# A change to a kernel

A Trainium2 kernel in raw Bass. Each change is traced through the code before it is run; then its result is given, and at the end why.

## The inputs

From the reference program:

~~~python
kernel_name = 'mk_conv_seq_d2_conv_nhwc256_87b617'
~~~

The reference program's inputs, by name, type and shape:

~~~text
x: float32 [4, 64, 64, 256]
L0_conv_norm_g: float32 [256]
L0_conv_norm_b: float32 [256]
L0_conv_in_proj_W: float32 [256, 768]
L0_conv_fwd_xproj_W: float32 [384, 64]
L0_conv_fwd_dt_W: float32 [48, 384]
L0_conv_fwd_dt_b: float32 [384]
L0_conv_fwd_A_log: float32 [384, 8]
L0_conv_fwd_D: float32 [384]
L0_conv_bwd_xproj_W: float32 [384, 64]
L0_conv_bwd_dt_W: float32 [48, 384]
L0_conv_bwd_dt_b: float32 [384]
L0_conv_bwd_A_log: float32 [384, 8]
L0_conv_bwd_D: float32 [384]
L0_conv_dw_kernel: float32 [3, 3, 1, 384]
L0_conv_pw_W: float32 [384, 384]
L0_conv_gate: float32 [384]
L0_conv_out_W: float32 [384, 256]
L0_conv_norm2_g: float32 [256]
L0_conv_norm2_b: float32 [256]
L0_conv_fuse_W1: float32 [256, 512]
L0_conv_fuse_b1: float32 [512]
L0_conv_fuse_W2: float32 [512, 256]
L0_conv_fuse_b2: float32 [256]
L1_conv_Wf: float32 [256, 32]
L1_conv_bf: float32 [32]
L1_conv_Wg: float32 [256, 32]
L1_conv_bg: float32 [32]
L1_conv_Wh: float32 [256, 256]
L1_conv_bh: float32 [256]
L1_conv_Wo: float32 [256, 256]
L1_conv_bo: float32 [256]
L1_conv_gamma: float32 [1]
~~~

## The kernel

This version passes the check below. Parts that the changes do not touch are left out, as marked.

~~~python
from contextlib import ExitStack
import concourse.bass as bass
from concourse import mybir
ALU = mybir.AluOpType
ACT = mybir.ActivationFunctionType
AX = mybir.AxisListType
F32 = mybir.dt.float32
F32R = mybir.dt.float32r
P = 128
B, H, W, C = 4, 64, 64, 256
INNER = 384
STATES = 8
# ... lines 13 to 16 left out
CB = INNER // P
TOK = 512
TILES = B * H * W // TOK
PER_IMAGE = H * W // TOK
ROWS = TOK // W
T = 4
# ... lines 23 to 45 left out
CHAINS = 2 * STATES
STATE_BANK_BEFORE = {0: 12 - CHAINS, 1: 15 - CHAINS, 2: 14 - CHAINS, 15: 13}
PIECES = 3
# ... lines 49 to 55 left out
def jobs(front, offsets, begun):
    skip = "bc" if begun else "ab"
    return [step[:5] if step.startswith("conv") else step for step, at in map(target, PE_ORDER)
            if is_back(step) != front and at in offsets and not (step.startswith("conv") and step[-1] in skip)]
NEXT_JOBS, OWN_JOBS, FRONT_JOBS = (jobs(True, at, False) for at in ((1,), (0,), (0, 1)))
BACK_JOBS = jobs(False, (-1,), False)
FRONT_BANKS, BACK_BANKS, STATE_BANKS = 3, 2, 3
# ... lines 63 to 65 left out
OWN_AT = (STATES - 1, STATES)
# ... lines 67 to 69 left out
def slot_ops(q):
    ops = []
    for i in range(4):
        ops.append((q, FIRST_HALF[i]))
        if q > 0 and i < 3:
            ops.append((q - 1, SECOND_HALF[i]))
    if q - 1 in OWN_AT:
        ops[ops.index((q - 1, "z3"))] = (q - 1, "m3")
        ops.append((q - 1, "z3"))
# ... lines 79 to 83 left out
def part_of_slot(q, j):
    ops = slot_ops(q)
    cut = [len(ops) * i // PIECES for i in range(PIECES + 1)]
# ... lines 87 to 114 left out
    before = begun_in(it - 1) if exact(it) else begun_in(it)
# ... lines 116 to 134 left out
    for step, n in counts:
# ... lines 136 to 142 left out
def layer0(nc, keep, x, w, f_d, g_d, v_d, xres_d):
    ctx = ExitStack()
    with ctx:
        def sb(name, shape, dt=F32):
            return ctx.enter_context(nc.sbuf_tensor(name, shape, dt))
        def sem(name):
            return ctx.enter_context(nc.semaphore(name))
# ... lines 150 to 153 left out
        in_w = over("in_w", "keys_max", 0, [KB, 2 * INNER])
        xproj_w = over("xproj_w", "values_high", 7680, [KB, P])
        dt_w = over("dt_w", "values_low", 6144, [INNER])
        pw_w = over("pw_w", "values_low", 7040, [CB, INNER])
# ... lines 158 to 166 left out
        at = iter(range(n_cols))
        g1_c, b1_c, g2_c, b2_c = ([next(at) for _ in range(KB)] for _ in range(4))
        df_c, db_c, gate_c = ([next(at) for _ in range(CB)] for _ in range(3))
        fb1_c = [next(at) for _ in range(4)]
        bh_c = [next(at) for _ in range(KB)]
        mix = sb("mix", [P, 4, CB])
        diag = sb("mix_diag", [P, 2, CB, P])
        fg_bias = sb("fg_bias", [P, 1])
        in_bias = sb("in_bias", [P, 2 * CB])
        proj_bias = sb("proj_bias", [P, 1])
        mixed_bias = sb("mixed_bias", [P, CB])
        halo_bias = sb("halo_bias", [P, CB, 2 * TILES])
        eps = sb("eps", [P, 1])
        rates = over("rates", "values_high", 0, [2, STATES, INNER])
        bias_row = sb("bias_row", [64 + RANK, 2 * INNER + C], F32R)
        dtb_row = bias_row[:, 0:2 * INNER].rearrange("p (d c) -> p d c", d=2)
        b2_row = bias_row[:, 2 * INNER:]
        two = sb("two", [64 + RANK, P], F32R)
        taps = sb("taps", [P, CB, 9])
        edge = sb("edge", [P, 2 * TILES])
# ... lines 187 to 193 stand in the diff
        xp = sb("xp", [P, 2, CB, ROWS + 2, W + 2])
        proj_sb = over("proj_sb", "values_low", 6528, [TOK])
        bc = over("bc", "values_high", 7936, [2, T, 2, 2 * STATES])
        bcm = sb("bcm", [P, 2, 2, 2, STATES])
        direct = sb("direct", [P, 2, 2, 2, 1])
        dt = over("dt", "values_low", 0, [2, 2, T, INNER])
        x_win = over("x_win", "values_high", 6144, [T, INNER])
        u = over("u", "keys", 0, [2, T, INNER])
        q_sb = sb("q_sb", [P, CB, TOK])
        gel = sb("gel", [P, CB, TOK])
        dec = sb("dec", [P, RING, T - 1, INNER])
        y_tok = sb("y_tok", [P, 2, T, INNER])
        y_ch = sb("y_ch", [P, CB, TOK])
        conv_sb = y_ch
# ... lines 208 to 214 stand in the diff
        hid = sb("hid", [P, 2 * KB, TOK])
        h2 = hid[:, 0:2, :].rearrange("p i (t c) -> p (i t) c", t=2)
        v_st = hid[:, :, :].bitcast(F32R).rearrange("p (i t) c -> p i t c", i=2)
        fg_hi = sb("fg_hi", [P, TOK], F32R)
        fg_lo = sb("fg_lo", [P, TOK], F32R)
# ... lines 220 to 225 stand in the diff
        taps_ok = sem("taps_ok")
        bias_ok = sem("bias_ok")
        bias_raw = dt[0:66, 0, 0, 0:3, :].rearrange("p t c -> p (t c)")[:, 0:2 * INNER + C]
        x_tok = x.rearrange("b (j wr dr) (wc dc) c -> (b j) dr dc wr wc c", wr=ROWS // 2, dr=2, dc=2)
        x_row = x.rearrange("b h w c -> (b h) w c")
        def load_front(sp, f):
            for t in range(T):
                sp.dma_start(xf[:, t, :], x_tok[f, t // 2, t % 2]).then_inc(x_loaded, 16)
            above = 0 if f == 0 else ROWS * f - 1
            below = B * H - 1 if f == TILES - 1 else ROWS * f + ROWS
            sp.dma_start(xf[0:W, T, :], x_row[above]).then_inc(x_loaded, 16)
            sp.dma_start(xf[W:P, T, :], x_row[below]).then_inc(x_loaded, 16)
        def load_back(sp, g):
            for t in range(T):
                sp.dma_start(xb[:, t, :], x_tok[g, t // 2, t % 2]).then_inc(xb_loaded, 16)
        def state(q):
            return psS[q % STATE_BANKS if q < CHAINS - 1 else 1][:, 0:INNER]
        stats1_ok = sem("stats1_ok")
        std1_ok, std2_ok = sem("std1_ok"), sem("std2_ok")
        log1_ok, log2_ok = sem("log1_ok"), sem("log2_ok")
        norm1_ok, norm2_ok = sem("norm1_ok"), sem("norm2_ok")
        front_full = sem("front_full")
        front_out = sem("front_out")
        rates_ok = sem("rates_ok")
        u_mul = sem("u_mul")
        arg_ok = sem("arg_ok")
        acc_ok = sem("acc_ok")
        direct_ok = sem("direct_ok")
        own_ok = sem("own_ok")
        exp_ok = sem("exp_ok")
        state_ok = sem("state_ok")
        stats2_ok = sem("stats2_ok")
        back_full = sem("back_full")
        back_dve = sem("back_dve")
        back_act = sem("back_act")
        fg_high = sem("fg_high")
        v_high = sem("v_high")
        fg_stored = sem("fg_stored")
        v_stored = sem("v_stored")
        res_stored = sem("res_stored")
        apart = sem("apart")
# ... lines 267 to 274 left out
        def steps(order, k, part):
            here = {"front": (1,), "noback": (0, 1), "all": (-1, 0, 1), "tail": (-1, 0), "back": (-1,)}[part]
# ... lines 277 to 279 left out
        def iterations(body):
            body(-1, 1, "front")
# ... lines 282 to 285 left out
            body(TILES, 0, "back")
        block = ctx.enter_context(nc.Block())
        @block.sync
        def _(sp):
# ... lines 290 to 305 left out
            def body(k, par, part):
                g = k - 1
                if part in ("all", "front", "noback") and not (exact(k) and k + 2 > TILES - 1):
# ... lines 309 to 312 left out
                if part == "back":
                    load_next_values()
                if part in ("all", "tail", "back"):
                    sp.wait_ge(back_dve, emptied(g, "w21")[1])
                    sp.dma_start(xres_d[g], xb[:, :, :]).then_inc(res_stored, 16)
                    sp.wait_ge(back_dve, emptied(g, "fg0")[1])
                    for dst, r0, parts in ((f_d, 0, (fg_hi, fg_hi, fg_lo)), (g_d, CK, (fg_hi, fg_lo, fg_hi))):
                        for i, src in enumerate(parts):
                            sp.dma_start(dst[g, i * CK:(i + 1) * CK, :],
                                         src[r0:r0 + CK, :].bitcast(F32)).then_inc(fg_stored, 16)
# ... lines 323 to 334 left out
        def _(pe):
            def turn(out, in_):
                return pe.transpose(out, in_, ident[:, :])
            def front(step, f, par):
# ... lines 339 to 345 left out
                if n is not None and not (kind == "conv" and step[-1] in "bc"):
                    pe.wait_ge(front_out, n)
                if kind == "xnt":
                    if i == "0":
                        pe.wait_ge(norm1_ok, f + 1)
                    for t in range(T):
                        mm = turn(bank[:, t * P:(t + 1) * P], xf[:, t, int(i) * P:int(i) * P + P])
                elif kind == "xnth":
                    for kb in range(KB):
                        mm = turn(bank[:, kb * P:(kb + 1) * P], xf[:, T, kb * P:(kb + 1) * P])
                elif kind in ("inx", "z", "proj"):
                    if kind == "inx":
                        cb, dr = int(i) // 2, int(i) % 2
                        outs, src = bank[:, 0:TOK // 2 + W], xnt[:, :, dr, :]
                        wts = in_w[:, :, cb * P:(cb + 1) * P]
                    else:
                        outs = bank[:, :].rearrange("p (h n) -> p h n", h=2)
                        src = xnt[:, :, :, 0:TOK // 2]
                        c0 = INNER + int(i or 0) * P
# ... lines 365 to 367 left out
                    for kb in range(KB):
                        mm = pe.matmul(outs, wts[:, kb, :], src[:, kb], start=kb == 0, stop=kb == KB - 1)
# ... lines 370 to 401 left out
                elif step.startswith("dt"):
# ... lines 403 to 411 left out
                    for d in range(2):
                        r0 = 64 * d
                        pe.matmul(banks[d][:, 0:INNER], proj_sb[r0:r0 + RANK, t * P:(t + 1) * P],
                                  dt_w[r0:r0 + RANK, :], start=True, stop=False)
                    for d in range(2):
                        r0 = 64 * d
                        mm = pe.matmul(banks[d][:, 0:INNER], two[r0:r0 + RANK, :], dtb_row[r0:r0 + RANK, d, :],
# ... lines 419 to 426 left out
            def back(step, g, par):
# ... lines 428 to 437 left out
                if kind == "yt":
                    pe.wait_ge(front_out, front_job(g, f"pw{i}"))
                    pe.matmul(bank[:, :], diag[:, 0, i, :], gel[:, i, :], start=True, stop=False)
                    for dr in range(2):
                        src = xp[:, par, i, 1 + dr:dr + ROWS:2, 1:W + 1].rearrange("p wr (wc dc) -> p dc wr wc", dc=2)
                        pe.matmul(bank[:, dr * 256:(dr + 1) * 256], diag[:, 1, i, :], src, start=False, stop=False)
# ... lines 444 to 457 left out
                elif kind == "h2t":
                    if i == 0:
                        pe.wait_ge(norm2_ok, g + 1)
# ... lines 461 to 477 left out
                elif kind == "x1t":
                    if i == 0:
                        pe.wait_ge(back_dve, emptied(g, "w21")[1])
                    for t in range(T):
                        mm = turn(bank[:, t * P:(t + 1) * P], xb[:, t, i * P:(i + 1) * P])
# ... lines 483 to 507 left out
            def body(k, par, part):
                for step, tile, at in steps(PE_ORDER, k, part):
                    if part == "back":
                        for r in EARLY_PE.get(step, []):
                            early_max(r)
                    if is_back(step):
                        back(step, tile, 1 - par)
                    else:
                        front(step, tile, 1 - par if at == 1 else par)
            iterations(body)
        @block.scalar
        def _(act):
            tables = []
            def table(name):
                if tables[-1:] != [name]:
                    act.preload_act_table_set(name)
                    tables.append(name)
            def front(step, f, par):
                if f == 0 and step in ("ln1_std", "ln1_norm"):
                    return
                if step == "ln1_std":
                    table("natural_log_exp_and_others")
                    act.wait_ge(stats1_ok, 3 * f + 2)
                    nc.scalar.activation(std1[:, :, :], mv1[:, :, 1:2], ACT.Ln, bias=eps[:, :]).then_inc(log1_ok, 1)
                    act.wait_ge(log1_ok, f + 1)
                    nc.scalar.activation(std1[:, :, :], std1[:, :, :], ACT.Exp, scale=-0.5).then_inc(std1_ok, 1)
                    return
                if step == "ln1_norm":
                    act.wait_ge(stats1_ok, 3 * f + 3)
                    for i in range(T + 1):
                        last = nc.scalar.activation(xf[:, i, :], xf[:, i, :], ACT.Identity, scale=std1[:, i, :],
                                                    bias=shift1[:, i, :])
                    last.then_inc(norm1_ok, 1)
# ... lines 541 to 548 left out
                if job in ("xnt0", "xnt1"):
                    last = nc.scalar.activation(xnt[:, int(job[-1]), :, 0:TOK // 2],
                                                bank[:, :].rearrange("p (h n) -> p h n", h=2), ACT.Copy)
                elif job == "xnth":
                    last = nc.scalar.activation(xnt[:, :, :, TOK // 2:], bank[:, 0:KB * P].rearrange(
                        "p (kb h n) -> p kb h n", kb=KB, h=2), ACT.Copy)
                elif job.startswith("inx"):
                    cb, dr = int(job[-1]) // 2, int(job[-1]) % 2
                    nc.scalar.activation(x_ch[:, cb, dr * 256:(dr + 1) * 256], bank[:, 0:TOK // 2], ACT.Identity,
                                         scale=mix[:, 0, cb:cb + 1], bias=mixed_bias[:, cb:cb + 1])
                    if job == "inx0" and f > 1:
                        act.wait_ge(back_full, back_job(f - 2, "yt2"))
                    dst = xp[:, par, cb, 1 + dr:dr + ROWS:2, 1:W + 1].rearrange("p wr (wc dc) -> p dc wr wc", dc=2)
                    nc.scalar.activation(dst, bank[:, 0:TOK // 2].rearrange(
                        "p (dc wr wc) -> p dc wr wc", dc=2, wr=ROWS // 2), ACT.Identity, bias=in_bias[:, cb:cb + 1])
                    last = nc.scalar.activation(xp[:, par, cb, dr * (ROWS + 1), 1:W + 1], bank[:, TOK // 2:TOK // 2 + W],
                                                ACT.Identity, scale=edge[:, bass.ds(2 * f + dr, 1)],
                                                bias=halo_bias[:, cb, bass.ds(2 * f + dr, 1)])
                elif job == "proj":
                    last = nc.scalar.activation(proj_sb[:, :], bank[:, :], ACT.Identity, bias=proj_bias[:, :])
                elif job == "bct":
# ... lines 570 to 575 stand in the diff
                        src = bank[:, :].rearrange("p (wr dr wc dc) -> p dr dc wr wc", dr=2, dc=2, wr=ROWS // 2)
                        last = nc.scalar.activation(
                            conv_sb[:, int(job[-1]), dr * 256:(dr + 1) * 256].rearrange(
                                "p (dc wr wc) -> p dc wr wc", dc=2, wr=ROWS // 2), src[:, dr], ACT.Copy)
                elif job.startswith("dt"):
                    d, t = "fb".index(job[2]), int(job[3])
                    if t == 0 and f == 0:
                        act.wait_ge(loaded, 16 * n_loads)
                    if t == 0 and f > 1:
                        act.wait_ge(u_mul, multiplied(f - 2, d, T - 1))
                        act.wait_ge(arg_ok, CHAINS * (f - 2) + STATES * (d + 1))
                    last = nc.scalar.activation(dt[:, par, d, t, :], bank[:, 0:INNER], ACT.Silu)
                elif job.startswith("z"):
                    cb = int(job[-1])
                    if not (exact(f) and f == 0):
                        act.wait_ge(back_dve, emptied(f - 1, f"yt{cb}")[1])
                    last = nc.scalar.activation(q_sb[:, cb, :], bank[:, :], ACT.Silu,
                                                bias=in_bias[:, CB + cb:CB + cb + 1])
                elif job.startswith("pw"):
# ... lines 595 to 598 left out
                elif job.startswith("xk"):
# ... lines 600 to 602 left out
                    last = nc.scalar.activation(x_win[:, :, i * P:(i + 1) * P],
                                                bank[:, :].rearrange("p (t c) -> p t c", t=T), ACT.Copy)
                last.then_inc(front_out, 1)
            def back(step, g, par):
                if step == "ln2_std":
                    table("natural_log_exp_and_others")
                    act.wait_ge(stats2_ok, 3 * g + 2)
                    nc.scalar.activation(std2[:, :, :], mv2[:, :, 1:2], ACT.Ln, bias=eps[:, :]).then_inc(log2_ok, 1)
                    act.wait_ge(log2_ok, g + 1)
                    nc.scalar.activation(std2[:, :, :], std2[:, :, :], ACT.Exp, scale=-0.5).then_inc(std2_ok, 1)
                    return
                if step == "ln2_norm":
                    act.wait_ge(stats2_ok, 3 * g + 3)
                    if not (exact(g) and g == 0):
                        act.wait_ge(v_stored, 32 * g)
                    for i in range(T):
                        last = nc.scalar.activation(h2[:, i, :], xb[:, i, :], ACT.Identity, scale=std2[:, i, :],
                                                    bias=shift2[:, i, :])
                    last.then_inc(norm2_ok, 1)
                    return
                bank = psB[BACK_JOBS.index(step) % BACK_BANKS]
                i = int(step[-1])
                if step.startswith("w1"):
                    table("gelu_and_others")
                act.wait_ge(back_full, back_job(g, step))
                if step.startswith("h2t"):
                    nc.scalar.activation(xt[:, i, :], bank[:, :], ACT.Identity, scale=col[:, g2_c[i]:g2_c[i] + 1],
                                         bias=col[:, b2_c[i]:b2_c[i] + 1]).then_inc(back_act, 1)
                elif step.startswith("w1"):
                    nc.scalar.activation(hid[:, i, :], bank[:, :], ACT.Gelu,
                                         bias=col[:, fb1_c[i]:fb1_c[i] + 1]).then_inc(back_act, 1)
                elif step.startswith("x1t"):
                    nc.scalar.activation(xt[:, i, :], bank[:, :], ACT.Copy).then_inc(back_act, 1)
                elif step == "fg0":
                    if not (exact(g) and g == 0):
                        act.wait_ge(fg_stored, 96 * g)
                    nc.scalar.activation(fg_hi[0:2 * CK, :], bank[0:2 * CK, :], ACT.Identity,
                                         bias=fg_bias[0:2 * CK, :]).then_inc(fg_high, 1)
                elif step.startswith("v"):
                    nc.scalar.activation(v_st[:, i, :, 0:C], bank[:, :].rearrange("p (t c) -> p t c", t=2),
                                         ACT.Copy).then_inc(v_high, 1)
            def decays(k, q):
                table("natural_log_exp_and_others")
                act.wait_ge(arg_ok, CHAINS * k + q + 1)
                if not (exact(k) and k == 0 and q < STATE_BANKS):
                    act.wait_ge(state_ok, chain_done(k, STATE_BANK_BEFORE.get(q, q - STATE_BANKS), "z3"))
# ... lines 649 to 651 left out
            def own_terms(k, par):
                act.wait_ge(u_mul, multiplied(k, 0, T - 1))
                act.wait_ge(direct_ok, 2 * k + 2)
                if k > 1:
                    act.wait_ge(back_full, back_job(k - 2, "yt2"))
                for t in (0, T - 1):
                    nc.scalar.activation(y_tok[:, par, t, :], u[:, 0, t, :], ACT.Copy,
                                         scale=direct[:, par, t // (T - 1), 0, :]).then_inc(own_ok, 1)
            def body(k, par, part):
                for step, tile, at in steps(ACT_ORDER, k, part):
# ... lines 662 to 665 left out
                    elif is_back(step) or step.startswith("ln2"):
                        back(step, tile, 1 - par)
                    else:
                        front(step, tile, 1 - par if at == 1 else par)
            iterations(body)
        @block.gpsimd
        def _(pool):
            def multiply(f, step, par):
# ... lines 674 to 677 left out
                if t == 0 and not (exact(f) and f == 0):
                    pool.wait_ge(state_ok, TILE_OPS * f if d == 1 else state_op(f - 1, STATES - 1, "z3"))
                nc.gpsimd.tensor_tensor(u[:, d, t, :], dt[:, par, d, t, :], x_win[:, t, :], ALU.mult).then_inc(u_mul, 1)
            def exponents(k, q, par):
                d, n = q // STATES, q % STATES
# ... lines 683 to 685 left out
                for j in range(1, T):
                    last = nc.gpsimd.tensor_tensor(dec[:, q % RING, j - 1, :], dt[:, par, d, token_of(d, j), :],
                                                   rates[:, d, n, :], ALU.mult)
                last.then_inc(arg_ok, 1)
            def last_step(k, q, par):
                d = q // STATES
# ... lines 692 to 696 left out
                pool.wait_ge(state_ok, state_op(k, q, "z3"))
                nc.gpsimd.tensor_tensor(y_tok[:, par, t, :], y_tok[:, par, t, :], dec[:, q % RING, T - 2, :],
                                        ALU.add).then_inc(acc_ok, 1)
            def body(k, par, part):
                for step, tile, at in steps(POOL_ORDER, k, part):
                    if step.startswith("um"):
                        multiply(tile, step, (1 - par) if at else par)
                    elif step.startswith("arg"):
                        exponents(tile, int(step[3:]), (1 - par) if at else par)
                    elif step.startswith("acc"):
                        last_step(tile, int(step[3:]), (1 - par) if at else par)
            pool.wait_ge(rates_ok, 2 * STATES)
            iterations(body)
            pool.wait_ge(acc_ok, CHAINS * TILES)
            pool.wait_ge(state_ok, TILE_OPS * TILES)
            pool.wait_ge(front_full, front_job(TILES - 1, "pw2"))
            nc.gpsimd.memset(keep["keys"][96:P, :, :].bitcast(F32), 0.0).then_inc(keep["const_ok"], 1)
            pool.wait_ge(keep["const_ok"], 1)
            nc.gpsimd.memset(keep["keys"][96:96 + 2 * QT, :, :].bitcast(F32), 1.0).then_inc(keep["const_ok"], 1)
        @block.vector
        def _(dve):
            def norm_step(what, tile, x_in, n, stats, mv, std, shift, ok, std_ok, norm_ok):
                base = 3 * tile
                if what == "stats":
                    for i in range(n):
                        last = nc.vector.bn_stats(stats[:, i, :], x_in[:, i, :])
                elif what == "mean":
                    if not (exact(tile) and tile == 0):
                        dve.wait_ge(norm_ok, tile)
                    dve.wait_ge(ok, base + 1)
                    dve.sem_inc(apart, 1)
                    for i in range(n):
                        last = nc.vector.bn_aggr(mv[:, i, :], stats[:, i, :])
                else:
                    dve.wait_ge(ok, base + 2)
                    dve.wait_ge(std_ok, tile + 1)
                    last = nc.vector.scalar_tensor_tensor(shift[:, :, :], mv[:, :, 0:1], -1.0, std[:, :, :],
                                                          ALU.mult, ALU.mult)
                last.then_inc(ok, 1)
            def front(step, f, par):
                if step.startswith("ln1") and f == 0:
                    return
                if step.startswith("ln1") and step != "ln1_std":
                    if step == "ln1_stats":
                        dve.wait_ge(x_loaded, 96 * (f + 1))
                    norm_step(step[4:], f, xf, T + 1, stats1, mv1, std1, shift1, stats1_ok, std1_ok, norm1_ok)
# ... lines 743 to 749 stand in the diff
                                            ALU.add).then_inc(direct_ok, 1)
            def back(step, g, par):
                if step.startswith("ln2"):
                    if step == "ln2_stats":
                        dve.wait_ge(back_dve, emptied(g, "out1")[1])
                    norm_step(step[4:], g, xb, T, stats2, mv2, std2, shift2, stats2_ok, std2_ok, norm2_ok)
                    return
                if not step.startswith(("yt", "out", "w2", "v", "fg")):
                    return
                bank = psB[BACK_JOBS.index(step) % BACK_BANKS]
                i = int(step[-1])
                if step == "fg0":
                    dve.wait_ge(fg_high, g + 1)
                    nc.vector.scalar_tensor_tensor(fg_lo[0:2 * CK, :], bank[0:2 * CK, :], fg_bias[0:2 * CK, :],
                                                   fg_hi[0:2 * CK, :].bitcast(F32), ALU.add,
                                                   ALU.subtract).then_inc(back_dve, 1)
                    return
                if step.startswith("v"):
                    dve.wait_ge(v_high, 2 * g + i + 1)
                    nc.vector.tensor_tensor(v_st[:, i, :, C:2 * C], bank[:, :].rearrange("p (t c) -> p t c", t=2),
                                            v_st[:, i, :, 0:C].bitcast(F32), ALU.subtract).then_inc(back_dve, 1)
                    return
                dve.wait_ge(back_full, back_job(g, step))
                if step.startswith("yt"):
                    dve.wait_ge(front_out, front_job(g, f"z{i}"))
                    nc.vector.tensor_tensor(y_ch[:, i, :], bank[:, :], q_sb[:, i, :],
                                            ALU.mult).then_inc(back_dve, 1)
                else:
                    half = xb[:, 2 * i:2 * i + 2, :].rearrange("p t c -> p (t c)")
                    if step == "out0":
                        dve.wait_ge(xb_loaded, 16 * T * (g + 1))
                    nc.vector.tensor_tensor(half, bank[:, :], half, ALU.add).then_inc(back_dve, 1)
            def states(k, par, slot, j):
                def scalar(q, t, what):
                    at = q % STATES + (STATES if what == "c" else 0)
                    return bc[:, par, t, q // STATES, at:at + 1]
                def done(q, op):
                    dve.wait_ge(state_ok, state_op(k, q, op))
                def y_before(q, step):
                    if q % STATES > 0:
# ... lines 790 to 792 left out
                for q, op in part_of_slot(slot, j):
                    kind, step = op[0], int(op[1])
                    d, s_t = q // STATES, state(q)
                    t = token_of(d, step)
                    if op == "p1":
                        if q == 0:
                            dve.wait_ge(direct_ok, 2 * k + 2)
                            if not (exact(k) and k < 2):
                                dve.wait_ge(back_full, back_job(k - 2, "yt2"))
                        if q % STATES == 0:
# ... lines 803 to 805 left out
                        nc.vector.scalar_tensor_tensor(s_t, u[:, d, t0, :], scalar(q, t0, "b"), s_t,
                                                       ALU.mult, ALU.mult).then_inc(state_ok, 1)
                    elif kind == "m":
                        done(q, "y2")
                        nc.vector.scalar_tensor_tensor(s_t, s_t, scalar(q, t, "c"), dec[:, q % RING, T - 2, :],
                                                       ALU.mult, ALU.mult).then_inc(state_ok, 1)
                    elif kind == "z" and q in OWN_AT:
                        done(q, "m3")
                        dve.wait_ge(u_mul, multiplied(k, 1, T - 1))
                        nc.vector.scalar_tensor_tensor(dec[:, q % RING, T - 2, :], u[:, 1, t, :],
                                                       direct[:, par, t // (T - 1), 1, :], s_t,
                                                       ALU.mult, ALU.add).then_inc(state_ok, 1)
                    elif kind == "z":
                        done(q, "y2")
                        nc.vector.scalar_tensor_tensor(dec[:, q % RING, T - 2, :], s_t, scalar(q, t, "c"),
                                                       dec[:, q % RING, T - 2, :], ALU.mult,
                                                       ALU.mult).then_inc(state_ok, 1)
                    elif kind == "p":
                        done(q, "y1")
                        dve.wait_ge(exp_ok, 2 * (CHAINS * k + q) + 2)
                        nc.vector.tensor_tensor(s_t, s_t, dec[:, q % RING, step - 1, :],
                                                ALU.mult).then_inc(state_ok, 1)
                    elif kind == "s":
                        done(q, f"p{step}")
                        nc.vector.scalar_tensor_tensor(s_t, u[:, d, t, :], scalar(q, t, "b"), s_t,
                                                       ALU.mult, ALU.add).then_inc(state_ok, 1)
                    else:
                        y_t = y_tok[:, par, t, :]
                        done(q, f"s{step}")
                        if q == 0:
                            nc.vector.tensor_scalar(y_t, s_t, scalar(q, t, "c"), None, ALU.mult).then_inc(state_ok, 1)
                        else:
                            y_before(q, step)
                            nc.vector.scalar_tensor_tensor(y_t, s_t, scalar(q, t, "c"), y_t,
                                                           ALU.mult, ALU.add).then_inc(state_ok, 1)
            def finish_weights():
                dve.wait_ge(loaded, 16 * n_loads)
                nc.vector.tensor_tensor(keep["res_bc"][:, :], keep["res_bc"][:, :], bo_bc, ALU.add).then_inc(res_ok, 1)
                dve.wait_ge(res_ok, 1)
                nc.vector.tensor_scalar(keep["res_bc"][:, :], keep["res_bc"][:, :], gamma_sb[:, 0:1], None, ALU.mult)
                for cb in range(CB):
                    for tap in range(9):
                        last = nc.vector.tensor_scalar(conv_w[:, cb, tap, :], eye[:, :], taps[:, cb, tap:tap + 1], None,
                                                       ALU.mult)
                for kind in range(2):
                    for cb in range(CB):
                        last = nc.vector.tensor_scalar(diag[:, kind, cb, :], ident[:, :], mix[:, 1 + kind, cb:cb + 1],
                                                       None, ALU.mult)
                last.then_inc(taps_ok, 1)
            def early_reduce(r):
                dve.wait_ge(early_full, r + 1)
                qt, j = r // PER_IMAGE, r % PER_IMAGE
                nc.vector.tensor_reduce(keep["part_max"][:, qt, j:j + 1], psF[r % FRONT_BANKS][:, :], AX.X,
                                        ALU.max).then_inc(early_out, 1)
            def body(k, par, part):
                for step, tile, at in steps(DVE_ORDER, k, part):
                    if part == "back":
                        for r in EARLY_DVE.get(step, []):
                            early_reduce(r)
                    if step.startswith("st"):
                        states(k, par, int(step[2:]) // PIECES, int(step[2:]) % PIECES)
                    elif is_back(step) or step.startswith("ln2"):
                        back(step, tile, 1 - par)
                    else:
                        front(step, tile, 1 - par if at == 1 else par)
                    if tile == 0 and step == "ln1_shift":
                        finish_weights()
            iterations(body)
FIRST_LOADS, FIRST_VECTORS = 5, 6
def prepare(nc, w, m):
    ctx = ExitStack()
    with ctx:
        def sem(name):
            return ctx.enter_context(nc.semaphore(name))
        wh, wo, wh_t = (m["hid"][:, i, :].rearrange("p (b c) -> p b c", b=KB) for i in range(3))
        bh_rep = m["hid"][:, 3, 0:KB * P].rearrange("p (b c) -> p b c", b=KB)
        bo_bc = m["bo_bc"]
        in_raw = m["gel"][:, :, :].rearrange("p cb n -> p (cb n)").rearrange("p (kb n) -> p kb n", kb=KB)
        in_g = m["q_sb"][:, :, :].rearrange("p cb n -> p (cb n)").rearrange("p (kb n) -> p kb n", kb=KB)
        in_gt = m["x_win"][:, 0:CB, 0:KB * P]
        xproj_raw = m["xt"][:, 0, 0:CB * P].rearrange("p (cb n) -> p cb n", cb=CB)
        xproj_g = m["xt"][:, 1, 0:KB * P].rearrange("p (kb n) -> p kb n", kb=KB)
        col, mix = m["col"], m["mix"]
        bias_raw = m["bias_raw"]
        ident, ones = m["ident"], m["ones"]
        ps, psB, psD = m["psF"], m["psB"], m["psS"]
        loaded, bias_loaded = m["loaded"], m["bias_loaded"]
        x_loaded, stats1_ok, std1_ok, log1_ok = m["x_loaded"], m["stats1_ok"], m["std1_ok"], m["log1_ok"]
        rates_ok, bias_ok = m["rates_ok"], m["bias_ok"]
        a_rows = m["y_tok"][:, :, :, :].rearrange("p a t c -> p (a t c)").rearrange("p (c n) -> p n c", n=STATES)
        rate_banks = (m["psS"][0], m["psS"][1], m["psS"][2], m["psB"][1])
        xf, stats1, mv1, std1, shift1 = m["xf"], m["stats1"], m["mv1"], m["std1"], m["shift1"]
        rates_made = sem("rates_made")
# ... lines 899 to 918 left out
        for i, (weight, bias) in enumerate((("Wf", "bf"), ("Wg", "bg"))):
            loads.append((m["fg_w"][:, :, i * CK:(i + 1) * CK], rows(w[weight])))
            loads.append((m["fg_bias"][i * CK:(i + 1) * CK, 0:1], w[bias].rearrange("(p o) -> p o", o=1)))
        for cb in range(CB):
            for i in range(QUARTERS):
                o0, c0 = CK * ((i + cb) % QUARTERS), cb * P + CK * i
                loads.append((m["pw_w"][o0:o0 + CK, cb, :], w["pw_W"][c0:c0 + CK, :]))
        vectors = []
        for c, v in ((m["g1_c"], w["norm_g"]), (m["b1_c"], w["norm_b"]), (m["gate_c"], w["gate"]),
                     (m["bh_c"], w["bh"]), (m["df_c"], w["fwd_D"]), (m["db_c"], w["bwd_D"]),
                     (m["g2_c"], w["norm2_g"]), (m["b2_c"], w["norm2_b"]), (m["fb1_c"], w["fuse_b1"])):
            vectors.append((col[:, c[0]:c[-1] + 1], channels(v)))
        biases = []
        for d, v in enumerate((w["fwd_dt_b"], w["bwd_dt_b"])):
            for r0 in (0, 64):
                biases.append((bias_raw[r0:r0 + 2, d * INNER:(d + 1) * INNER], v.partition_broadcast(2)))
        biases.append((bias_raw[0:2, 2 * INNER:], w["fuse_b2"].partition_broadcast(2)))
        dw = w["dw_kernel"].rearrange("kh kw o (cb p) -> cb p (kh kw o)", p=P)
        for cb in range(CB):
            vectors.append((m["taps"][:, cb, :], dw[cb]))
        n_first = FIRST_LOADS + FIRST_VECTORS
        n_loads = len(loads) + len(vectors) - n_first
        with nc.Block() as block:
            @block.sync
            def _(sp):
# ... lines 944 to 946 left out
                for dst, src in loads[:FIRST_LOADS]:
                    sp.dma_start(dst, src).then_inc(loaded_first, 16)
                for dst, src in vectors[:FIRST_VECTORS]:
                    sp.dma_start(dst, src, allow_slow_non_contiguous=True).then_inc(loaded_first, 16)
                m["load_front"](sp, 0)
                for dst, src in biases:
                    sp.dma_start(dst, src).then_inc(bias_loaded, 16)
                for dst, src in loads[FIRST_LOADS:]:
                    sp.dma_start(dst, src).then_inc(loaded, 16)
                for dst, src in vectors[FIRST_VECTORS:]:
                    sp.dma_start(dst, src, allow_slow_non_contiguous=True).then_inc(loaded, 16)
# ... lines 958 to 978 left out
            def _(act):
                act.preload_act_table_set("natural_log_exp_and_others")
                for i in range(2 * STATES):
                    act.wait_ge(rates_made, i // 2 + 1)
                    nc.scalar.activation(m["rates"][:, i % 2, i // 2, :], rate_banks[i % 4][:, 0:INNER],
                                         ACT.Exp).then_inc(rates_ok, 1)
                act.wait_ge(stats1_ok, 2)
                act.wait_ge(built, 4)
                nc.scalar.activation(std1[:, :, :], mv1[:, :, 1:2], ACT.Ln, bias=m["eps"][:, :]).then_inc(log1_ok, 1)
                act.wait_ge(log1_ok, 1)
                nc.scalar.activation(std1[:, :, :], std1[:, :, :], ACT.Exp, scale=-0.5).then_inc(std1_ok, 1)
                act.wait_ge(stats1_ok, 3)
                for i in range(T + 1):
                    last = nc.scalar.activation(xf[:, i, :], xf[:, i, :], ACT.Identity, scale=std1[:, i, :],
                                                bias=shift1[:, i, :])
                last.then_inc(m["norm1_ok"], 1)
# ... lines 995 to 999 left out
            def _(pe):
                pe.wait_ge(built, 4)
                pe.wait_ge(m["rates_loaded"], 32)
                for n in range(STATES):
                    if n > 1:
                        pe.wait_ge(rates_ok, 2 * n - 2)
                    for d in range(2):
                        mm = pe.matmul(rate_banks[(2 * n + d) % 4][:, 0:INNER], ones[64 * d:64 * d + 1, :],
# ... lines 1008 to 1024 left out
                pe.wait_ge(rates_ok, 2 * STATES)
# ... lines 1026 to 1045 left out
            def _(dve):
                dve.wait_ge(loaded_first, 16 * n_first)
                dve.wait_ge(built, 4)
                for kb in range(KB):
                    c = m["g1_c"][kb]
                    last = nc.vector.tensor_scalar(in_g[:, kb, :], in_raw[:, kb, :], col[:, c:c + 1], None, ALU.mult)
# ... lines 1052 to 1056 left out
                for jb in range(KB):
                    c = m["bh_c"][jb]
                    last = nc.vector.tensor_scalar(bh_rep[:, jb, :], ones[:, :], col[:, c:c + 1], None, ALU.mult)
                last.then_inc(dve_ok, 1)
                dve.wait_ge(x_loaded, 96)
                for i in range(T + 1):
                    last = nc.vector.bn_stats(stats1[:, i, :], xf[:, i, :])
                last.then_inc(stats1_ok, 1)
                dve.wait_ge(stats1_ok, 1)
                for i in range(T + 1):
                    last = nc.vector.bn_aggr(mv1[:, i, :], stats1[:, i, :])
                last.then_inc(stats1_ok, 1)
                bias_row = m["bias_row"]
                parts = [(bias_row[r0:r0 + 2, 0:n], bias_raw[r0:r0 + 2, 0:n], r0)
                         for r0, n in ((0, 2 * INNER + C), (64, 2 * INNER))]
# ... lines 1072 to 1076 left out
                dve.wait_ge(stats1_ok, 2)
                dve.wait_ge(std1_ok, 1)
                nc.vector.scalar_tensor_tensor(shift1[:, :, :], mv1[:, :, 0:1], -1.0, std1[:, :, :],
                                               ALU.mult, ALU.mult).then_inc(stats1_ok, 1)
# ... lines 1081 to 1085 left out
                for row, raw, r0 in parts:
                    last = nc.vector.tensor_scalar(raw, raw, ident[r0:r0 + 2, r0 + 1:r0 + 2], None, ALU.mult)
                last.then_inc(bias_ok, 1)
                dve.wait_ge(bias_ok, 3)
                for row, raw, r0 in parts:
                    last = nc.vector.scalar_tensor_tensor(row, row.bitcast(F32), ident[r0:r0 + 2, r0:r0 + 1], raw,
                                                          ALU.mult, ALU.add)
# ... lines 1093 to 1096 left out
                for cb in range(CB):
                    nc.vector.tensor_scalar(m["halo_bias"][:, cb, :], m["edge"][:, :], m["in_bias"][:, cb:cb + 1], None,
                                            ALU.mult)
# ... lines 1100 to 1108 left out
                nc.vector.tensor_scalar(mix[:, 0, :], mix[:, 0, :], 0.5, None, ALU.mult)
# ... lines 1110 to 1112 left out
                nc.vector.tensor_tensor(mix[:, 2, :], mix[:, 3, :], mix[:, 0, :], ALU.mult).then_inc(split_done_dve, 1)
                nc.vector.tensor_tensor(m["mixed_bias"][:, :], m["in_bias"][:, 0:CB], mix[:, 0, :], ALU.mult)
# ... lines 1115 to 1122 left out
for _r in range(KEYS):
    MAX_AT.setdefault(_r * MAX_STEPS // KEYS, []).append(_r)
# ... lines 1125 to 1129 left out
def layer1(nc, keep, f_d, g_d, v_d, xres_d, out):
    ctx = ExitStack()
    with ctx:
        def sb(name, shape, dt=F32):
            return ctx.enter_context(nc.sbuf_tensor(name, shape, dt))
        def ps(name):
            return ctx.enter_context(nc.psum_tensor(name, [P, 512], F32))
        def sem(name):
            return ctx.enter_context(nc.semaphore(name))
# ... lines 1139 to 1260 left out
        def _(pe):
            def scores_max(c, par, half, r, keys):
                if r == 0:
                    pe.wait_ge(g_loaded[par], 16 * (half + 1))
                    if keys is not None:
# ... lines 1266 to 1281 left out
            def values_high(c, m, cb):
# ... lines 1283 to 1286 left out
                for v in (vh, vl):
                    mm = pe.matmul(ps_o[cb][:, :], v[:, m, cb * P:(cb + 1) * P], ph[:, m % DEPTH, :],
                                   start=m == 0 and v is vh, stop=False)
# ... lines 1290 to 1359 left out
        def _(act):
# ... lines 1361 to 1363 left out
            def take_o(c):
                act.wait_ge(lo_done[0], KEYS * c + KEYS + DEPTH)
                act.wait_ge(turn_full, 2 * c + 2)
                nc.scalar.activation(o_ch[:, 0, :], ps_o[0][:, :], ACT.Copy).then_inc(o_out[0], 1)
            def take_sums(c):
# ... lines 1369 to 1371 left out
                nc.scalar.activation(sums[:, :], ps_a[:, :], ACT.Copy).then_inc(sums_out, 1)
# ... lines 1373 to 1389 left out
        def _(dve):
# ... lines 1391 to 1405 left out
            def shift_rows(c, par):
                dve.wait_ge(bcast_ok, c + 1)
                nc.vector.tensor_tensor(gq[par][96:P, :].rearrange("p (q n) -> p q n", q=QT),
                                        ps_m[0][96:P, None, 0:P].broadcast_to([32, QT, P]),
                                        own_rows[96:P, :, None].broadcast_to([32, QT, P]), ALU.mult).then_inc(max_ok, 1)
# ... lines 1411 to 1423 left out
            def invert(c):
# ... lines 1425 to 1432 left out
                nc.vector.tensor_scalar(total[:, :], ps_t[:, 0:QT], gamma_sb[:, 0:1], None, ALU.mult).then_inc(total_ok, 1)
            def write_out(c, par, half):
# ... lines 1435 to 1438 left out
                for i in range(QT // 2):
                    qt = QT // 2 * half + i
                    nc.vector.scalar_tensor_tensor(res[:, par, qt, :], ps_t[:, i * C:(i + 1) * C], total[:, qt:qt + 1],
                                                   res[:, par, qt, :], ALU.mult, ALU.add).then_inc(turn_out, 1)
# ... lines 1443 to 1526 left out
~~~

## The check

Each version is built for the chip and then run in the instruction-level simulator with its race detector on. The run must end, and the outputs must be finite and agree with the reference within bounds. A version can fail by a data race, a semaphore race, a deadlock, NaN or inf, wrong values, a read of memory that it has not written, or a refusal by the build. The simulator fills memory that was never written with NaN and refuses most reads of bytes that still belong to an earlier tile.

## Change 1, to the kernel above

~~~diff
--- before.py
+++ after.py
@@ -187,7 +187,6 @@
         res_bc = keep["res_bc"]
         xf = over("xf", "keys_max", 2816, [T + 1, C])
         stats1 = sb("stats1", [P, T + 1, 6])
-        mv1 = sb("mv1", [P, T + 1, 2])
         std1 = sb("std1", [P, T + 1, 1])
         shift1 = sb("shift1", [P, T + 1, 1])
         xnt = over("xnt", "keys_max", 1536, [KB, 2, TOK // 2 + W])
@@ -208,7 +207,6 @@
         x_ch = y_ch
         xb = sb("xb", [P, T, C])
         stats2 = sb("stats2", [P, T, 6])
-        mv2 = sb("mv2", [P, T, 2])
         std2 = sb("std2", [P, T, 1])
         shift2 = sb("shift2", [P, T, 1])
         xt = sb("xt", [P, KB, TOK])
@@ -220,6 +218,9 @@
         psF = [ctx.enter_context(nc.psum_tensor(f"psF{i}", [P, 512], F32)) for i in range(FRONT_BANKS)]
         psB = [ctx.enter_context(nc.psum_tensor(f"psB{i}", [P, 512], F32)) for i in range(BACK_BANKS)]
         psS = [ctx.enter_context(nc.psum_tensor(f"psS{i}", [P, 512], F32)) for i in range(STATE_BANKS)]
+        mv1 = psS[2][:, INNER:INNER + 2 * T + 2].rearrange("p (t s) -> p t s", s=2)
+        mv2 = psS[2][:, INNER + 16:INNER + 16 + 2 * T].rearrange("p (t s) -> p t s", s=2)
+        c_ends = psS[1][:, INNER:INNER + 8 * STATES].rearrange("p (f e d n) -> p f e d n", f=2, e=2, d=2)
         rates_loaded = sem("rates_loaded")
         x_loaded = sem("x_loaded")
         xb_loaded = sem("xb_loaded")
@@ -570,6 +571,7 @@
                     if not (exact(f) and f < 2):
                         act.wait_ge(state_ok, TILE_OPS * (f - 1))
                     src = bank[:, :].rearrange("p (t d r) -> p t d r", t=T, d=2)[:, :, :, RANK:RANK + 2 * STATES]
+                    nc.scalar.activation(c_ends[:, par, :, :, :], src[:, 0:T:T - 1, :, STATES:2 * STATES], ACT.Copy)
                     last = nc.scalar.activation(bc[:, par, :, :, :], src, ACT.Copy)
                 elif job.startswith("conv"):
                     for dr in range(2):
@@ -743,7 +745,7 @@
                 elif step == "gd_mul":
                     dve.wait_ge(front_out, front_job(f, "bct"))
                     nc.vector.tensor_tensor(bcm[:, par, :, :, :], bc[:, par, 0:T:T - 1, :, 0:STATES],
-                                            bc[:, par, 0:T:T - 1, :, STATES:2 * STATES], ALU.mult).then_inc(direct_ok, 1)
+                                            c_ends[:, par, :, :, :], ALU.mult).then_inc(direct_ok, 1)
                 elif step == "gd_sum":
                     dve.wait_ge(direct_ok, 2 * f + 1)
                     nc.vector.tensor_reduce(direct[:, par, :, :, :], bcm[:, par, :, :, :], AX.X,
~~~

### Trace

1. Hunks in order.
- Hunk 1 removes the SBUF tensor `mv1`.
- Hunk 2 removes the SBUF tensor `mv2`.
- Hunk 3 defines `mv1` as `psS[2]` columns 384..393, `mv2` as `psS[2]` columns 400..407, and `c_ends` as `psS[1]` columns 384..447, shaped [f=2, e=2, d=2, n=8].
- Hunk 4 adds a ScalarE Copy in job `bct` from the front bank into `c_ends[:, par]`.
- Hunk 5 makes `gd_mul` on VectorE read `c_ends[:, par]` as its second input instead of `bc`.

2. Bounds and overlap. `INNER` = 384 and a bank holds 512 fp32. `mv1` has 10 columns for (T+1)×2 = 10 values, `mv2` has 8, `c_ends` has 64 and ends at 447. `state(q)` uses `[:, 0:INNER]` and the rate matmuls use `rate_banks[...][:, 0:INNER]`. No new range shares bytes with another user, and no new PSUM is allocated. The new ranges do share banks with the states.

3. Legality. All new PSUM writes are fp32 from ScalarE or VectorE. `gd_mul` has one PSUM tensor input. The shift op `scalar_tensor_tensor(shift, mv[:, :, 0:1], -1.0, std, ...)` has one PSUM input. GpSimd and DMA touch none of the three names in the printed lines. The Copy maps `src[:, 0:T:T - 1, :, STATES:2 * STATES]`, shape [2, 2, 8], onto `c_ends[:, par]`, shape [2, 2, 8]. These are the values `bc[:, par, 0:T:T - 1, :, STATES:2 * STATES]` held, so the product is unchanged.

4. Byte-level order on `c_ends`. The new Copy carries no increment; its neighbour, the `bc` Copy, is `last` and increments `front_out`. `gd_mul` waits `dve.wait_ge(front_out, front_job(f, "bct"))`. The Trainium skill, "PSUM — Partial Sum Buffer", calls the ScalarE queue strict FIFO, so the write goes ahead of the incrementing Copy. Reuse of slot `par` by tile f+2 sits behind `act.wait_ge(state_ok, TILE_OPS * (f - 1))`: all state ops of the slot's previous tile, whose `p1` waited on `direct_ok >= 2k + 2`, after `gd_mul`. Byte reuse is closed.

5. Is the bank `psS[1]` free when ScalarE writes `c_ends`? The same page states that two engines touching one bank × quadrant at once collide, at disjoint columns too and reads included. All these operands span 128 partitions. For tile f the `bct` job waits for TILE_OPS×(f−1) state ops, which covers tiles 0..f−2 only. For f = 2 that is tile 0; for f = 17, tiles 0..15; for f = 31, tiles 0..29. For f = 1 there is no such wait. Tile f−1's chains on `psS[1]` are q = 1, 4, 7, 10, 13 and q = 15, each a VectorE read and write of `s_t`. `bc` is double-buffered by `par`, and no printed wait places the Copy after tile f−1's chains. In the other direction, VectorE sees `front_out` for `bct` of f only at `gd_mul` of f. That wait orders no chain on bank 1 issued before that point against the Copy. The exact positions come from `ACT_ORDER` and `DVE_ORDER`, which are left out.

6. `mv1` in the first phase, `prepare`. `rate_banks` = (psS0, psS1, psS2, psB1). TensorE writes bank `(2n + d) % 4`: with d = 0, n = 1, 3, 5, 7 write `psS[2]`. ScalarE reads `rate_banks[i % 4]`, so `psS[2]` at i = 2, 6, 10, 14. VectorE writes `mv1` by `bn_aggr` after `loaded_first`, `built >= 4`, `x_loaded >= 96` and `stats1_ok >= 1`. None of these printed waits is `rates_made` or `rates_ok`. TensorE's printed waits are `built`, `rates_loaded` and `rates_ok`; ScalarE's `act.wait_ge(stats1_ok, 2)` comes only after all 16 Exp reads. So VectorE's write into `psS[2]` is unordered against four matmuls and four ScalarE reads of that bank. Lines 1052 to 1056 are left out.

7. `mv1` and `mv2` in steady state. `ln1_std` and `ln2_std` have ScalarE read `mv[:, :, 1:2]` after `stats_ok >= 3·tile + 2`, which orders it behind `bn_aggr`. VectorE's own wait for that read is at the shift step, `dve.wait_ge(std_ok, tile + 1)`. State ops on `psS[2]` (q = 2, 5, 8, 11, 14) issued between mean and shift overlap the ScalarE read if VectorE has waited for no later ScalarE instruction before them. Conversely `bn_aggr` writes `psS[2]` with no wait on `exp_ok`, while `decays` waits on `state_ok` for a state bank before lines 649 to 651, which are left out.

8. Data survival. A matmul with `start=True` clears written-bits, not data, so `mv1` keeps its values; every new range is written before its first read. NaN or an unwritten read does not arise.

9. Weighing. Shapes, operands and values hold, and no wait changed, so no deadlock or semaphore race is expected. Three cross-engine sharings of a PSUM bank have no ordering line. The first met is `bn_aggr` into `mv1` against the rate matmuls and Exp reads on `psS[2]`; the `c_ends` Copy against state ops on `psS[1]` follows from tile 1 on. The forecast is a PSUM bank conflict reported as a data race.

Verdict before the run: it fails with a data race (chance of passing: 14 in 100).

### Result

The version failed with a data race.

~~~text
PsumBankConflict: PSUM bank conflict (core 0): DVE WRITE(psS2) and the earlier Activation READ(psS2) both use PSUM bank 7, partitions 0-31, and nothing orders them: the earlier instruction is Activation instruction #15 and engine DVE is only synchronized with Activation instructions through #12.
Prior Instruction I-175 : ACT Activation wait:S[rates_made]>=8 out=[dt.float32@rates_58_set+2688:[[6144, 128], [1, 384]]] in=[dt.float32@psS2_set:[[512, 128], [1, 384]], 0, 1, 0] func=ActivationFunctionType.Exp  update:S[rates_ok]++1
Current Instruction I-279 : DVE BNStatsAggregate wait:S[stats1_ok]>=1 out=[dt.float32@psS2_set+384:[[512, 128], [1, 2]]] in=[dt.float32@stats1_set:[[30, 128], [1, 6]]] 
~~~

## Why change 1 failed

Another version passed the same check. Against the failing version (the hunks that bear on the fault; 4 others are left out):

~~~diff
--- before.py
+++ after.py
@@ -187,6 +187,7 @@
         res_bc = keep["res_bc"]
         xf = over("xf", "keys_max", 2816, [T + 1, C])
         stats1 = sb("stats1", [P, T + 1, 6])
+        mv1 = sb("mv1", [P, T + 1, 2])
         std1 = sb("std1", [P, T + 1, 1])
         shift1 = sb("shift1", [P, T + 1, 1])
         xnt = over("xnt", "keys_max", 1536, [KB, 2, TOK // 2 + W])
@@ -207,6 +208,7 @@
         x_ch = y_ch
         xb = sb("xb", [P, T, C])
         stats2 = sb("stats2", [P, T, 6])
+        mv2 = sb("mv2", [P, T, 2])
         std2 = sb("std2", [P, T, 1])
         shift2 = sb("shift2", [P, T, 1])
         xt = sb("xt", [P, KB, TOK])
@@ -218,9 +220,6 @@
         psF = [ctx.enter_context(nc.psum_tensor(f"psF{i}", [P, 512], F32)) for i in range(FRONT_BANKS)]
         psB = [ctx.enter_context(nc.psum_tensor(f"psB{i}", [P, 512], F32)) for i in range(BACK_BANKS)]
         psS = [ctx.enter_context(nc.psum_tensor(f"psS{i}", [P, 512], F32)) for i in range(STATE_BANKS)]
-        mv1 = psS[2][:, INNER:INNER + 2 * T + 2].rearrange("p (t s) -> p t s", s=2)
-        mv2 = psS[2][:, INNER + 16:INNER + 16 + 2 * T].rearrange("p (t s) -> p t s", s=2)
-        c_ends = psS[1][:, INNER:INNER + 8 * STATES].rearrange("p (f e d n) -> p f e d n", f=2, e=2, d=2)
         rates_loaded = sem("rates_loaded")
         x_loaded = sem("x_loaded")
         xb_loaded = sem("xb_loaded")
@@ -571,7 +571,6 @@
                     if not (exact(f) and f < 2):
                         act.wait_ge(state_ok, TILE_OPS * (f - 1))
                     src = bank[:, :].rearrange("p (t d r) -> p t d r", t=T, d=2)[:, :, :, RANK:RANK + 2 * STATES]
-                    nc.scalar.activation(c_ends[:, par, :, :, :], src[:, 0:T:T - 1, :, STATES:2 * STATES], ACT.Copy)
                     last = nc.scalar.activation(bc[:, par, :, :, :], src, ACT.Copy)
                 elif job.startswith("conv"):
                     for dr in range(2):
~~~

The change puts `mv1` in `psS[2]` from column `INNER` = 384, matching `psS2_set+384` in I-279. In `prepare`, `psS[2]` is also a rate bank: ScalarE reads `rate_banks[i % 4][:, 0:INNER]`, bank 2 at i = 2, 6, 10, 14. I-175 waits `rates_made>=8`, so `i // 2 + 1` = 8 and i is 14 or 15; its input `psS2` makes it 14. I-279, the first `bn_aggr` into `mv1`, waits only `stats1_ok>=1`. The message says VectorE knows ScalarE through #12 while this read is #15, so three further instructions are not covered. Columns 0..383 and 384..385 are disjoint; the conflict is per bank.

The Trainium skill, "PSUM — Partial Sum Buffer", gives the rule: two engines on one bank × quadrant collide even at disjoint columns, with error 1004 and wrong reads. Message and skill agree; on a chip the collision arises when the two accesses overlap in time.

The same `bn_aggr` line stands in the original kernel, where `mv1` was in SBUF and touched no bank. The passing version restores `mv1 = sb("mv1", [P, T + 1, 2])` and `mv2`, and deletes the three PSUM views and the `c_ends` Copy. That is a cure: this write no longer reaches PSUM.

The trace in hindsight. Step 6 decided it: it named `bn_aggr` into `mv1` against the Exp reads of `psS[2]` at i = 2, 6, 10, 14, and the message reports i = 14. Step 6 claimed too much when it called the write unordered against four matmuls and four ScalarE reads. The read at i = 14 is #15, so the reads at i = 2, 6 and 10 are at #11 or earlier, and the message shows VectorE ordered behind ScalarE through #12. Those three reads, and the matmuls they waited for through `rates_made`, were ordered; of the four reads only the last was open. The step had noted that lines 1052 to 1056 are left out. Steps 5 and 7 rested on the unprinted `ACT_ORDER`, `DVE_ORDER` and the tail of `decays`; their conflicts were not reached (not run). The passing version has neither: `c_ends` is gone and ScalarE reads `mv1` and `mv2` from SBUF.

To carry over. When a small SBUF tensor moves into spare columns of a PSUM bank, list every engine that touches that bank in every phase, setup included, and find a semaphore wait or a draining all-engine barrier between each cross-engine pair. Disjoint columns give no protection within one bank × quadrant.
